# A change to a kernel

A Trainium2 kernel in raw Bass. Each change is traced through the code before it is run; then its result is given, and at the end why.

## The inputs

The reference program's inputs, by name, type and shape:

~~~text
x: float32 [384, 1024]
src: int32 [6144]
dst: int32 [6144]
edge_type_5: int32 [6144]
L0_gnn_edge_type_weights: float32 [4]
L0_gnn_wq: float32 [1024, 1024]
L0_gnn_bq: float32 [1024]
L0_gnn_wk: float32 [1024, 1024]
L0_gnn_bk: float32 [1024]
L0_gnn_wv: float32 [1024, 1024]
L0_gnn_bv: float32 [1024]
L0_gnn_wiq: float32 [1024, 1024]
L0_gnn_biq: float32 [1024]
L0_gnn_wik: float32 [1024, 1024]
L0_gnn_bik: float32 [1024]
L0_gnn_wiv: float32 [1024, 1024]
L0_gnn_biv: float32 [1024]
L0_gnn_wo: float32 [1024, 1024]
L0_gnn_bo: float32 [1024]
L0_ffn_gate_w: float32 [8, 1024]
L0_ffn_w1: float32 [8, 1024, 704]
L0_ffn_w2: float32 [8, 704, 1024]
L0_ffn_w3: float32 [8, 1024, 704]
~~~

## The kernel

This version passes the check below. Parts that the changes do not touch are left out, as marked.

~~~python
from contextlib import ExitStack
import concourse.bass as bass
from concourse import mybir
P = 128
F32 = mybir.dt.float32
F16 = mybir.dt.float16
BF16 = mybir.dt.bfloat16
I32 = mybir.dt.int32
ALU = mybir.AluOpType
ACT = mybir.ActivationFunctionType
AX = mybir.AxisListType
ds = bass.ds
W_SCALE = 64.0
W_BACK = 1.0 / W_SCALE
ABSENT = 1.0e30
EPS = 1e-5
SLOTS = 6
def gnn_moe_kernel(nc, x_d, src_d, dst_d, etype_d, etw_d, wq, bq, wk, bk, wv, bv, wiq, biq,
                   wik, bik, wiv, biv, wo, bo, gate_w, w1, w2, w3, out_d):
    N, D = x_d.shape
    T = N // P
    KD = D // P
    E = src_d.shape[0]
    NB = E // P
    DH = 64
    NE = 4
# ... lines 27 to 33 left out
    with ExitStack() as ctx:
        def sb(name, shape, dt=F32):
            return ctx.enter_context(nc.sbuf_tensor(name, shape, dt))
# ... lines 37 to 47 stand in the diff
        xn = sb("xn", [P, T, D])
        xt = [sb("xt_hi", [P, KD, N], F16), sb("xt_lo", [P, KD, N], F16)]
        proj = {n: [sb(f"{n}t_hi", [P, KD, N], F16), sb(f"{n}t_lo", [P, KD, N], F16)] for n in "qkv"}
# ... lines 51 to 58 stand in the diff
        bias = sb("bias", [P, 7, KD])
# ... lines 60 to 62 left out
        probs = [sb(f"probs{b}", [P, N]) for b in range(2)]
        pt = [[sb(f"pt_{b}_{h}", [P, T, P], F16) for h in range(2)] for b in range(2)]
        att = [sb(f"att{b}", [P, T, P]) for b in range(2)]
        negmax = sb("negmax", [P, 6])
# ... lines 67 to 73 stand in the diff
        mhalf = sb("mhalf", [P, T])
        ident = sb("ident", [P, P])
# ... lines 76 to 82 left out
        edge = sb("edge", [P, 4, NB])
# ... lines 84 to 89 stand in the diff
        val_i = sb("val_i", [P, NB], I32)
        val = sb("val", [P, NB])
        OH = 4
        oh_src = [sb(f"oh_src{i}", [P, N], BF16) for i in range(OH)]
        oh_dst = [sb(f"oh_dst{i}", [P, N], BF16) for i in range(OH)]
        esum = sb("esum", [P, T, N])
        etyp = sb("etyp", [P, T, N], I32)
        mtmp = sb("mtmp", [P, T, N])
        same = mtmp[:].rearrange("p t n -> p (t n)")
        etw = sb("etw", [P, 4])
        sp_a = sb("sp_a", [P, 4])
        sp_b = sb("sp_b", [P, 4])
        sp_c = sb("sp_c", [P, 4])
        nsoft = sb("nsoft", [P, 4])
# ... lines 104 to 113 left out
        before = sb("before", [P, NE, NE])
        after = sb("after", [P, NE, NE])
# ... lines 116 to 125 left out
        x_in = [sem(f"x_in{t}") for t in range(T)]
        edges_in = sem("edges_in")
        bias_in = sem("bias_in")
        bias_turned = sem("bias_turned")
        bias_ready = sem("bias_ready")
        etw_in = sem("etw_in")
        gate_in = sem("gate_in")
        raw_in = [sem(f"raw_in{i}") for i in range(SLOTS)]
        out_done = sem("out_done")
# ... lines 135 to 140 stand in the diff
        edges_f_ready = sem("edges_f_ready")
# ... lines 142 to 147 left out
        edges_summed = sem("edges_summed")
        mask_step = sem("mask_step")
# ... lines 150 to 158 stand in the diff
        y_split = sem("y_split")
        t3_turned = sem("t3_turned")
        t3_hi = sem("t3_hi")
        t3_split = sem("t3_split")
# ... lines 163 to 167 left out
        att_ready = sem("att_ready")
# ... lines 169 to 187 left out
        block = ctx.enter_context(nc.Block())
# ... lines 189 to 204 stand in the diff
            return f_w1(s) + 1
# ... lines 206 to 215 left out
        inner = [(wiq, "q"), (wik, "k"), (wiv, "v")]
        rows = lambda w: w.rearrange("(r p) i -> r p i", p=P)
        @block.sync
# ... lines 219 to 251 stand in the diff
                                     w[e].rearrange("(k p) c -> p k c", p=P)[:, :, col:col + HALF]
                                     ).then_inc(raw_in[slot], 16)
            for half, row in ((0, HID - HALF), (1, 0)):
                sp.dma_start(raw[5][HALF * half:HALF * (half + 1), :], w2[half, row:row + HALF, :]
                             ).then_inc(raw_in[5], 16)
            def step_loads(i, e, first):
# ... lines 258 to 260 left out
                for j, w in enumerate((w1, w3)):
                    sp.wait_ge(f_lo, f_w1(s - 2) + j + 1)
# ... lines 263 to 269 stand in the diff
                    return
                pe_, pi = (NE - 1, i - 1) if e == 0 else (e - 1, i)
                row = P * pi + (HALF if pe_ % 2 else 0)
                sp.wait_ge(f_lo, f_w2(s - 3) + 1)
# ... lines 274 to 287 left out
        def _(pool):
            steps = [0]
            def link(ins):
                steps[0] += 1
                ins.then_inc(pool_step, 1)
                pool.wait_ge(pool_step, steps[0])
# ... lines 294 to 311 left out
            pool.tensor_copy(iota[:], iota_i[:])
# ... lines 313 to 326 stand in the diff
            ins.then_inc(cwx_ready, 1)
        @block.tensor
        def _(pe):
            def turn3(c, out_bank_, srcs):
                for j in range(3):
# ... lines 332 to 354 stand in the diff
                        mm = pe.matmul(acc, w[wi][:, k, :], act[ai][:, k, :],
                                       start=(k == 0 and wi == 0 and ai == 0),
                                       stop=(k == KD - 1 and wi == 1))
                if last:
                    mm.then_inc(mm_done, 1)
# ... lines 360 to 379 left out
            for j in range(4):
                mm = pe.transpose(bank[7][:, 64 * j:64 * j + NB], edges_f[:, j, :], ident[0:NB, 0:NB])
            mm.then_inc(edges_turned, 1)
# ... lines 383 to 393 stand in the diff
                product(acc_bank[k % 2][:, 0:N], wb[k % 3], xt, range(KD), True)
# ... lines 395 to 398 left out
            per_unit = [3, 3, 3, 3, 2, 2]
# ... lines 400 to 407 stand in the diff
                    for _ in range(per_unit[k]):
# ... lines 409 to 411 left out
            def att_step(r, par, k, scores, tail, first):
                a = 6 * r + (k - 6)
                tp = 1 - par
# ... lines 415 to 422 stand in the diff
                    if k < 2:
# ... lines 424 to 426 left out
                    for n, (qi, ki) in enumerate(((0, 0), (0, 1), (1, 0))):
                        mm = pe.matmul(score_bank[k % 2][:, 0:N], q2[par][qi][lo:hi, P * t:P * (t + 1)],
                                       k2[par][ki][lo:hi, :], start=(n == 0), stop=(n == 2))
                    mm.then_inc(scored, 1)
# ... lines 431 to 438 stand in the diff
                    hh = kk // 3
                    c = turn_count(r, f"P{kk}", first) if k >= 2 else None
                    if k >= 2:
                        pe.wait_ge(t3_split, c + 1)
                    elif k == 1:
# ... lines 444 to 468 stand in the diff
                    pe.wait_ge(y_hi, 2 * r + (U_INNER + (m == 2)) if not (first and m == 0) else U_INNER - 1)
                    acc = acc_bank[(i + m) % 2][:, 0:N]
                    product(acc, wb[m], proj[n], range(0, 3), False)
                    if att_on:
                        att_step(r, 1 - i, 2 * m, True, tail, not tail)
                    product(acc, wb[m], proj[n], range(3, 6), False)
                    if att_on:
                        att_step(r, 1 - i, 2 * m + 1, True, tail, not tail)
                    product(acc, wb[m], proj[n], range(6, KD), True)
# ... lines 478 to 486 left out
                att_step(9, 0, k, False, True, False)
# ... lines 488 to 501 stand in the diff
                if r >= 1:
# ... lines 503 to 505 left out
            for k in range(KD):
                mm = pe.transpose(bank[7][:, NE * k:NE * (k + 1)], gate_n[:, P * k:P * (k + 1)], ident[0:NE, 0:NE])
# ... lines 508 to 514 stand in the diff
                for k in range(KD):
                    for xi, gi in ((0, 0), (0, 1), (1, 0)):
                        mm = pe.matmul(bank[7][:, 64 + NE * t:64 + NE * (t + 1)], xt[xi][:, k, P * t:P * (t + 1)],
# ... lines 518 to 563 left out
        def _(act):
            act.dma_start(edges_i[:, 0, :], src_d.rearrange("(b p) -> b p", p=P)).then_inc(edges_in, 16)
            act.dma_start(edges_i[:, 1, :], dst_d.rearrange("(b p) -> b p", p=P)).then_inc(edges_in, 16)
            act.dma_start(edges_i[:, 2, :], etype_d.rearrange("(b p) -> b p", p=P)).then_inc(edges_in, 16)
# ... lines 568 to 605 stand in the diff
            def att_step(r, par, k, scores, tail, first):
                a = 6 * r + (k - 6)
                tp = 1 - par
# ... lines 609 to 622 stand in the diff
                    act.activation(probs[k % 2][:], masked[k % 2][:], ACT.Exp, scale=-1.0,
                                   bias=negmax[:, k:k + 1], accum_out=rowsum[:, k:k + 1]).then_inc(prob_ready, 1)
# ... lines 625 to 635 stand in the diff
                    if m == 0:
                        y_part(it, k6, 3, biasq[:, ds(r, 1)], q2[i][0][:], None, -0.125 * W_BACK)
                    elif m == 1:
                        y_part(it, k6, 4, bias[:, 4, ds(r, 1)], k2[i][0][:], None, W_BACK)
# ... lines 640 to 643 left out
            with act.Fori(5, 8) as it:
                for i in range(2):
                    inner_phase(2 * it + (i - 8), it, i, True, True)
            for k in range(6):
# ... lines 648 to 656 stand in the diff
                    act.wait_ge(*wait)
                act.activation(wb[b][0][:].rearrange("p k c -> p (k c)"), raw[slot][:], ACT.Copy,
                               scale=W_SCALE).then_inc(f_hi, 1)
            f_part(0, w1_landed(0, 0, 0), 0, (mm_done, U_ALL - 1))
            f_part(1, w1_landed(0, 0, 1), 1, (mm_done, U_ALL))
# ... lines 662 to 669 stand in the diff
                b = par
# ... lines 671 to 693 left out
        def _(dve):
            counts = {}
            def link(ins, s):
# ... lines 697 to 730 stand in the diff
            link(dve.tensor_scalar(edges_f[:, 3, :], edges_i[:, 2, :], 0.0, 4.0, ALU.is_equal, ALU.mult), mask_step)
            link(dve.scalar_tensor_tensor(out=edges_f[:, 2, :], in0=edges_i[:, 2, :], scalar=-1.0,
                                          in1=edges_f[:, 3, :], op0=ALU.add, op1=ALU.add), mask_step)
            dve.scalar_tensor_tensor(out=edges_f[:, 3, :], in0=edges_i[:, 0, :], scalar=float(N),
                                     in1=edges_i[:, 1, :], op0=ALU.mult, op1=ALU.add).then_inc(edges_f_ready, 1)
            dve.wait_ge(etw_in, 16)
            link(dve.tensor_scalar(sp_c[:], etw[:], -1.0, None, ALU.mult), mask_step)
            dve.tensor_tensor(sp_a[:], etw[:], sp_c[:], ALU.max).then_inc(soft_a, 1)
            dve.wait_ge(edges_turned, 1)
# ... lines 740 to 752 stand in the diff
                    dve.wait_ge(mm_done, 6 * it + (k + 1))
                else:
                    dve.wait_ge(y_hi, hi_count)
                dve.tensor_scalar(y, acc_bank[k % 2][:, 0:N], scale, b, ALU.mult, ALU.add).then_inc(y_ready, 1)
# ... lines 757 to 760 left out
            def compare_keys(n):
# ... lines 762 to 764 left out
                for j in range(4):
                    b = 4 * n + j
                    ins = dve.scalar_tensor_tensor(out=same[:, P * (4 * (n % 2) + j):P * (4 * (n % 2) + j + 1)], in0=score_bank[n % 2][:, P * j:P * (j + 1)],
                                                   scalar=edge[:, 3, b:b + 1], in1=upper[:], op0=ALU.is_equal,
# ... lines 769 to 775 stand in the diff
                y_part(0, k, bias[:, n, i:i + 1], ybuf[k % 2][:], W_BACK, k + 1)
# ... lines 777 to 782 left out
            def one_hots(it, n):
# ... lines 784 to 789 left out
                dve.tensor_scalar(oh_dst[n % OH][:], iota[:], edge[:, 1, ds(b, 1)], val[:, ds(b, 1)],
                                  ALU.is_equal, ALU.mult).then_inc(oh_ready, 1)
            per_unit = [3, 3, 3, 3, 2, 2]
# ... lines 793 to 799 stand in the diff
                            dve.tensor_scalar(oh_src[n % OH][:], iota[:], edge[:, 0, b:b + 1], None, ALU.is_equal)
                            dve.tensor_scalar(oh_dst[n % OH][:], iota[:], edge[:, 1, b:b + 1], val[:, b:b + 1],
                                              ALU.is_equal, ALU.mult).then_inc(oh_ready, 1)
                        else:
                            one_hots(it, n)
                        n += 1
                    m, i = k // 2, k % 2
                    y_part(it, k, bias[:, m, ds(2 * it + i, 1)], ybuf[k % 2][:], W_BACK, 6 * it + (k + 1))
                    y_lo(6 * it + (k + 1), 6 * it + (k + 1), ybuf[k % 2][:], proj["qkv"[m]][0][:, 2 * it + i, :],
                         proj["qkv"[m]][1][:, 2 * it + i, :])
# ... lines 810 to 839 stand in the diff
                if (k == 0 and tail) or (k > 0 and scores):
                    kk = (k - 1) % 6
                    dve.wait_ge(prob_ready, a)
                    dve.reciprocal(rinv[:, kk:kk + 1], rowsum[:, kk:kk + 1]).then_inc(inv_ready, 1)
                if scores:
                    dve.tensor_tensor_reduce(out=masked[k % 2][:], in0=score_bank[k % 2][:, 0:N],
                                             in1=negmask[:, k % 3, :], scale=1.0, scalar=3.0e38, op0=ALU.add,
                                             op1=ALU.min, accum_out=negmax[:, k:k + 1]).then_inc(masked_max, 1)
# ... lines 848 to 868 stand in the diff
                    u1 = 6 * it + (k6 + 1)
                    if m == 0:
                        y_part(it, k6, biasq[:, ds(r, 1)], ybuf[0][:], -0.125 * W_BACK, 2 * r + (U_INNER + 1))
                        y_lo(u1, 2 * r + (U_INNER + 1), ybuf[0][:], q2[i][0][:], q2[i][1][:])
                    elif m == 1:
                        y_part(it, k6, bias[:, 4, ds(r, 1)], ybuf[1][:], W_BACK, 2 * r + (U_INNER + 2))
# ... lines 875 to 882 stand in the diff
                    inner_phase(2 * it + (i - 8), it, i, True, True)
# ... lines 884 to 887 left out
            def residual(r):
# ... lines 889 to 900 stand in the diff
            def f_part(f1, slot, b):
                dve.wait_ge(f_hi, f1)
                dve.scalar_tensor_tensor(out=wb[b][1][:].rearrange("p k c -> p (k c)"), in0=raw[slot][:],
# ... lines 904 to 920 stand in the diff
            link(dve.tensor_scalar(lg[:], logits, W_BACK, None, ALU.mult), route_step)
# ... lines 922 to 1001 left out
~~~

## The check

Each version is built for the chip and then run in the instruction-level simulator with its race detector on. The run must end, and the outputs must be finite and agree with the reference within bounds. A version can fail by a data race, a semaphore race, a deadlock, NaN or inf, wrong values, a read of memory that it has not written, or a refusal by the build. The simulator fills memory that was never written with NaN and refuses most reads of bytes that still belong to an earlier tile.

## Change 1, to the kernel above

~~~diff
--- before.py
+++ after.py
@@ -37,11 +37,11 @@
         def sem(name):
             return ctx.enter_context(nc.semaphore(name))
         bank = [ctx.enter_context(nc.psum_tensor(f"bank{i}", [P, 512], F32)) for i in range(8)]
-        turn_bank = bank[0:2]
         acc_bank = bank[2:4]
         score_bank = bank[4:6]
-        t3_bank = bank[6]
-        pv_bank = bank[7]
+        t3_bank = [bank[6], bank[0]]
+        pv_bank = [bank[7], bank[1]]
+        ln_bank = [bank[4], bank[5], bank[6], bank[0]]
         edge_bank = [bank[4], bank[5], bank[7]]
         out_bank = bank[2:8]
         x = sb("x", [P, T, D])
@@ -51,8 +51,8 @@
         q2 = [[sb(f"q2_{b}_{h}", [P, N], F16) for h in range(2)] for b in range(2)]
         k2 = [[sb(f"k2_{b}_{h}", [P, N], F16) for h in range(2)] for b in range(2)]
         v2 = [[sb(f"v2_{b}_{h}", [P, T, P], F16) for h in range(2)] for b in range(2)]
-        ot = [sb("ot_hi", [P, KD, N], F16), sb("ot_lo", [P, KD, N], F16)]
         raw = [sb(f"raw{i}", [P, D]) for i in range(SLOTS)]
+        wn = [[sb(f"wn{b}_{h}", [P, D], F16) for h in range(2)] for b in range(2)]
         wb = [[sb(f"w{b}_{h}", [P, KD, P], F16) for h in range(2)] for b in range(3)]
         ybuf = [sb(f"y{b}", [P, N]) for b in range(2)]
         yv = sb("yv", [P, N])
@@ -67,7 +67,7 @@
         rowsum = sb("rowsum", [P, 6])
         rinv = sb("rinv", [P, 6])
         negmask = sb("negmask", [P, T, N])
-        stats = sb("stats", [P, T, 2, 6])
+        stats = sb("stats", [P, T, KD, 6])
         mv = sb("mv", [P, T, 2])
         veps = sb("veps", [P, T])
         rstd = sb("rstd", [P, T])
@@ -84,6 +84,8 @@
         batch_i = sb("batch_i", [P, NB], I32)
         batch_e = sb("batch_e", [P, NB])
         keyb = sb("keyb", [P, NB, P])
+        ot_room = keyb[:].rearrange("p b c -> p (b c)").bitcast(F16)
+        ot = [ot_room[:, KD * N * h:KD * N * (h + 1)].rearrange("p (k n) -> p k n", k=KD) for h in range(2)]
         later = sb("later", [P, NB])
         keep = sb("keep", [P, NB])
         expo = sb("expo", [P, NB])
@@ -135,6 +137,7 @@
         consts = sem("consts")
         pool_step = sem("pool_step")
         norm_step = sem("norm_step")
+        norm2_step = sem("norm2_step")
         rstd_made = sem("rstd_made")
         xn_ready = sem("xn_ready")
         edge_step = sem("edge_step")
@@ -150,9 +153,9 @@
         mask_ready = sem("mask_ready")
         soft_a = sem("soft_a")
         soft_b = sem("soft_b")
-        w_turned = sem("w_turned")
         w_hi = sem("w_hi")
         w_lo = sem("w_lo")
+        w_in = [sem(f"w_in{b}") for b in range(3)]
         mm_done = sem("mm_done")
         y_ready = sem("y_ready")
         y_hi = sem("y_hi")
@@ -189,16 +192,23 @@
         U_INNER = 3 * KD
         U_OUT = 6 * KD
         U_ALL = 7 * KD
-        C_LN = KD
+        C_LN = 2 * T
         def c_base(r):
             return C_LN + 6 + 8 * (r - 2)
         C_OUT = c_base(9) + 2
         C_LN2 = C_OUT + KD
         def turn_count(r, what, first):
             if first:
-                return C_LN + ["V", "P0", "P1", "P2", "P3", "P4"].index(what)
-            order = ["P5", "O"] if isinstance(r, int) and r == 9 else ["V", "P5", "P0", "P1", "P2", "O", "P3", "P4"]
-            return c_base(r) + order.index(what)
+                return C_LN + turn_order(True).index(what)
+            return c_base(r) + turn_order(False, r).index(what)
+        def turn_order(first, r=None):
+            if first:
+                return ["V", "P0", "P1", "P2", "P3", "P4"]
+            if isinstance(r, int) and r == 9:
+                return ["P5", "O"]
+            return ["V", "P5", "P0", "P1", "P2", "O", "P3", "P4"]
+        def turn_parity(what, first, r=None):
+            return turn_order(first, r).index(what) % 2
         def f_w1(s):
             return 3 * s - 1 if not (isinstance(s, int) and s == 0) else 0
         def f_w3(s):
@@ -219,33 +229,35 @@
         def _(sp):
             for t in range(T):
                 sp.dma_start(x[:, t, :], x_d[P * t:P * (t + 1), :]).then_inc(x_in[t], 16)
-            for j, w in enumerate((wq, wk, wv)):
-                for i in range(2):
-                    sp.dma_start(raw[2 * j + i][:], rows(w)[i]).then_inc(raw_in[2 * j + i], 16)
-            with sp.Fori(1, 4) as it:
-                for j, w in enumerate((wq, wk, wv)):
-                    for i in range(2):
-                        s = 2 * j + i
-                        sp.wait_ge(w_turned, 12 * it + 2 * s - 10)
-                        sp.dma_start(raw[s][:], rows(w)[2 * it + i]).then_inc(raw_in[s], 16)
-            with sp.Fori(4, 8) as it:
-                for i in range(2):
-                    for j, (w, _) in enumerate(inner):
-                        s = 3 * i + j
-                        sp.wait_ge(w_turned, 12 * it + 2 * s - 10)
-                        sp.dma_start(raw[s][:], rows(w)[2 * it + (i - 8)]).then_inc(raw_in[s], 16)
-            for r in range(KD):
-                u = U_OUT + r
-                sp.wait_ge(w_turned, 2 * u - 10)
-                sp.dma_start(raw[u % SLOTS][:], rows(wo)[r]).then_inc(raw_in[u % SLOTS], 16)
+            outer = [(w, i) for w in (wq, wk, wv) for i in range(2)]
+            inner_w = [(w, i) for i in range(2) for w, _ in inner]
+            for k, (w, i) in enumerate(outer):
+                sp.dma_start(raw[k][:], rows(w)[i]).then_inc(raw_in[k], 16)
+            def turn_w(it, k, load=None):
+                sp.wait_ge(w_lo, 6 * it + (k + 1))
+                if load is not None:
+                    sp.dma_start(raw[k][:], load).then_inc(raw_in[k], 16)
+                for part in range(2):
+                    sp.dma_start_transpose(out=wb[k % 3][part][:], in_=wn[k % 2][part][:]
+                                           ).then_inc(w_in[k % 3], 16)
+            def round_(it, blocks, base):
+                for k, (w, i) in enumerate(blocks):
+                    turn_w(it, k, rows(w)[base + i])
+            round_(0, outer, 2)
+            with sp.Fori(1, 3) as it:
+                round_(it, outer, 2 * it + 2)
+            round_(3, inner_w, 0)
+            with sp.Fori(4, 7) as it:
+                round_(it, inner_w, 2 * it - 6)
+            round_(7, [(wo, i) for i in range(6)], 0)
+            for k in range(KD):
+                turn_w(8 + k // 6, k % 6, rows(wo)[6 + k] if k < 2 else None)
             def load13(slot, w, e, col):
                 dst = raw[slot][:].rearrange("p (k c) -> p k c", k=KD)
                 sp.dma_start(dst, w[e].rearrange("(k p) c -> p k c", p=P)[:, :, ds(col, P)]
                              ).then_inc(raw_in[slot], 16)
             for s in range(2):
                 for w, slot in ((w1, w1_slot[s]), (w3, w1_slot[s] + 1)):
-                    prev = {0: U_ALL - 2, 1: U_ALL - 1, 3: U_ALL - 5, 4: U_ALL - 4}[slot]
-                    sp.wait_ge(w_turned, 2 * prev + 2)
                     dst = raw[slot][:].rearrange("p (k c) -> p k c", k=KD)
                     for half, e, col in ((0, 2 * s, HID - HALF), (1, 2 * s + 1, 0)):
                         sp.dma_start(dst[:, :, HALF * half:HALF * (half + 1)],
@@ -263,7 +275,6 @@
                     load13(w1_slot[par] + j, w, e, col)
                 slot = w2_slot[1 - par]
                 if first and e == 0:
-                    sp.wait_ge(w_turned, 2 * (U_ALL - 6) + 2)
                     for half, row in ((0, HID - HALF), (1, 0)):
                         sp.dma_start(raw[slot][HALF * half:HALF * (half + 1), :],
                                      w2[2 + half, row:row + HALF, :]).then_inc(raw_in[slot], 16)
@@ -313,14 +324,17 @@
             pool.tensor_copy(batch_e[:], batch_i[:])
             link(pool.tensor_scalar(diag_w[:], ident[:], 2.0 ** (30 - 127), None, ALU.mult))
             pool.memset(negmax[:], 0.0).then_inc(consts, 1)
+            for t in range(T):
+                pool.wait_ge(norm_step, 4 * t + 4)
+                pool.tensor_tensor(rstd[:, t:t + 1], veps[:, t:t + 1], mhalf[:, t:t + 1], ALU.pow).then_inc(rstd_made, 1)
             pool.wait_ge(edge_step, 2)
             pool.tensor_copy(keyb[:, 0:24, :], edge[:, 3, 0:24].unsqueeze(2).to_broadcast([P, 24, P])
                              ).then_inc(keyb_ready, 1)
             pool.tensor_copy(keyb[:, 24:NB, :], edge[:, 3, 24:NB].unsqueeze(2).to_broadcast([P, 24, P])
                              ).then_inc(keyb_ready, 1)
-            for n in range(2):
-                pool.wait_ge(norm_step, (n + 1) * 10)
-                pool.tensor_tensor(rstd[:], veps[:], mhalf[:], ALU.pow).then_inc(rstd_made, 1)
+            for t in range(T):
+                pool.wait_ge(norm2_step, KD * T + 2 * (t + 1))
+                pool.tensor_tensor(rstd[:, t:t + 1], veps[:, t:t + 1], mhalf[:, t:t + 1], ALU.pow).then_inc(rstd_made, 1)
             pool.wait_ge(route_step, 11)
             for e in range(NE):
                 ins = pool.tensor_copy(cwx[e], cw[:, :, e].unsqueeze(2).to_broadcast([P, T, P]))
@@ -332,23 +346,17 @@
                     mm = pe.transpose(out_bank_[:, P * j:P * (j + 1)], srcs(j), ident[:])
                 mm.then_inc(t3_turned, 1)
             def layer_norm_turns(c0):
-                for t in range(T):
-                    pe.wait_ge(xn_ready, T * (1 if c0 else 0) + t + 1)
-                for k in range(KD):
-                    c = c0 + k
-                    if c >= 3:
-                        pe.wait_ge(t3_split, c - 2)
-                    turn3(c, bank[4 + k % 3], lambda j: xn[:, j, P * k:P * (k + 1)])
-            def turn_w(it, k, first=False):
-                pe.wait_ge(raw_in[k], 16 * (it + 1))
-                for half in range(2):
-                    if not first:
-                        pe.wait_ge(w_lo, 12 * it + (2 * k - 1 + half))
+                for c in range(2 * T):
+                    t, half = c // 2, c % 2
+                    pe.wait_ge(xn_ready, (T if c0 else 0) + t + 1)
+                    if c0 + c >= 4:
+                        pe.wait_ge(t3_split, c0 + c - 3)
                     for j in range(4):
-                        kk = 4 * half + j
-                        mm = pe.transpose(turn_bank[half][:, P * j:P * (j + 1)],
-                                          raw[k][:, P * kk:P * (kk + 1)], ident[:])
-                    mm.then_inc(w_turned, 1)
+                        k = 4 * half + j
+                        mm = pe.transpose(ln_bank[c % 4][:, P * j:P * (j + 1)], xn[:, t, P * k:P * (k + 1)], ident[:])
+                    mm.then_inc(t3_turned, 1)
+            def w_ready(it, k):
+                pe.wait_ge(w_in[k % 3], 64 * it + 32 * (k // 3 + 1))
             def product(acc, w, act, ks, last):
                 for k in ks:
                     for wi, ai in ((0, 0), (0, 1), (1, 0)):
@@ -383,11 +391,11 @@
             pe.wait_ge(bias_in, 16 * 7)
             pe.transpose(bank[3][:, 0:7 * KD], bias_rows[:], ident[0:7 * KD, 0:7 * KD]).then_inc(bias_turned, 1)
             layer_norm_turns(0)
-            turn_w(0, 0, first=True)
-            pe.wait_ge(t3_split, KD)
+            pe.wait_ge(t3_split, C_LN)
             for k in range(6):
-                turn_w(0 if k < 5 else 1, (k + 1) % 6)
-                pe.wait_ge(w_lo, 2 * k + 2)
+                w_ready(0, k)
+                if k == 1:
+                    pe.wait_ge(bias_ready, 1)
                 if k >= 2:
                     pe.wait_ge(y_hi, k - 1)
                     pe.wait_ge(y_ready, k - 1)
@@ -400,8 +408,7 @@
             with pe.Fori(1, 4) as it:
                 n = 0
                 for k in range(6):
-                    turn_w(it if k < 5 else it + 1, (k + 1) % 6)
-                    pe.wait_ge(w_lo, 12 * it + (2 * k + 2))
+                    w_ready(it, k)
                     pe.wait_ge(y_hi, 6 * it + (k - 1))
                     pe.wait_ge(y_ready, 6 * it + (k - 1))
                     product(acc_bank[k % 2][:, 0:N], wb[k % 3], xt, range(KD), True)
@@ -415,8 +422,8 @@
                 if k == 0 and scores:
                     c = turn_count(r, "V", first)
                     pe.wait_ge(y_ready, 3 * r + U_INNER)
-                    pe.wait_ge(t3_split, c)
-                    turn3(c, t3_bank, lambda j: yv[:, P * j:P * (j + 1)])
+                    pe.wait_ge(t3_split, c - 1)
+                    turn3(c, t3_bank[turn_parity("V", first)], lambda j: yv[:, P * j:P * (j + 1)])
                 if scores:
                     hh, t = k // 3, k % 3
                     lo, hi = DH * hh, DH * (hh + 1)
@@ -431,8 +438,8 @@
                 if (k == 0 and tail) or (k > 0 and scores):
                     c = turn_count(r, f"P{(k - 1) % 6}", first)
                     pe.wait_ge(prob_ready, a)
-                    pe.wait_ge(t3_split, c)
-                    turn3(c, t3_bank, lambda j: probs[(k - 1) % 2][:, P * j:P * (j + 1)])
+                    pe.wait_ge(t3_split, c - 1)
+                    turn3(c, t3_bank[turn_parity(f"P{(k - 1) % 6}", first, r)], lambda j: probs[(k - 1) % 2][:, P * j:P * (j + 1)])
                 if (k < 2 and tail) or (k >= 2 and scores):
                     kk = (k - 2) % 6
                     vb = v2[tp if k < 2 else par]
@@ -444,25 +451,24 @@
                         pe.wait_ge(t3_split, turn_count(r, "P5", False) + 1)
                     else:
                         pe.wait_ge(t3_split, c_base(r))
-                    if not (first and k == 2):
-                        pe.wait_ge(att_ready, a - 2)
+                    if not (first and k < 4):
+                        pe.wait_ge(att_ready, a - 3)
                     n = 0
                     for j in range(T):
                         for pi, vi in ((0, 0), (0, 1), (1, 0)):
-                            mm = pe.matmul(pv_bank[:, 0:DH], pt[k % 2][pi][:, j, :],
+                            mm = pe.matmul(pv_bank[k % 2][:, 0:DH], pt[k % 2][pi][:, j, :],
                                            vb[vi][:, j, DH * hh:DH * (hh + 1)], start=(n == 0), stop=(n == 8))
                             n += 1
                     mm.then_inc(pv_done, 1)
                 if k == 3 and tail:
                     c = turn_count(r, "O", False)
                     pe.wait_ge(att_ready, 6 * r - 6)
-                    pe.wait_ge(t3_split, c)
-                    turn3(c, t3_bank, lambda j: att[tp][:, j, :])
+                    pe.wait_ge(t3_split, c - 1)
+                    turn3(c, t3_bank[turn_parity("O", False, r)], lambda j: att[tp][:, j, :])
             def inner_phase(r, it, i, first, att_on, tail):
                 for m, n in enumerate("qkv"):
                     k6 = 3 * i + m
-                    turn_w(it if k6 < 5 else it + 1, (k6 + 1) % 6)
-                    pe.wait_ge(w_lo, 12 * it + (2 * k6 + 2))
+                    w_ready(it, k6)
                     if first:
                         pe.wait_ge(y_split, U_INNER - 4 + 2 * m)
                     pe.wait_ge(y_ready, 6 * it + (k6 - 1))
@@ -488,14 +494,12 @@
             def out_turn(r):
                 c = C_OUT + r
                 pe.wait_ge(y_ready, U_OUT + r + 1)
-                pe.wait_ge(t3_split, c)
-                turn3(c, t3_bank, lambda j: ybuf[r % 2][:, P * j:P * (j + 1)])
+                pe.wait_ge(t3_split, c - 1)
+                turn3(c, t3_bank[r % 2], lambda j: ybuf[r % 2][:, P * j:P * (j + 1)])
             pe.wait_ge(t3_split, C_OUT)
             for r in range(KD):
                 u = U_OUT + r
-                if r < KD - 1:
-                    turn_w((u + 1) // 6, (u + 1) % 6)
-                pe.wait_ge(w_lo, 2 * u + 2)
+                w_ready(u // 6, u % 6)
                 pe.wait_ge(y_ready, u - 1)
                 acc = acc_bank[u % 2][:, 0:N]
                 product(acc, wb[u % 3], ot, range(4), False)
@@ -508,7 +512,7 @@
             mm.then_inc(gate_turned, 1)
             out_turn(KD - 1)
             layer_norm_turns(C_LN2)
-            pe.wait_ge(t3_split, C_LN2 + KD)
+            pe.wait_ge(t3_split, C_LN2 + C_LN)
             pe.wait_ge(gate_split, 1)
             for t in range(T):
                 n = 0
@@ -568,38 +572,40 @@
             act.dma_start(etw[:], etw_d.partition_broadcast(P)).then_inc(etw_in, 16)
             for n, b in enumerate((bq, bk, bv, biq, bik, biv, bo)):
                 act.dma_start(bias_rows[KD * n:KD * (n + 1), :], b.rearrange("(r p) -> r p", p=P)).then_inc(bias_in, 16)
-            def split_turn(c, hi_count, src, dst):
-                act.wait_ge(t3_turned, c + 1)
-                act.activation(dst, src[:, 0:N], ACT.Copy).then_inc(t3_hi, 1)
-            def w_halves(it, k, b, wait_mm):
-                for half in range(2):
-                    if half == 0 and wait_mm is not None:
-                        act.wait_ge(mm_done, wait_mm)
-                    act.wait_ge(w_turned, 12 * it + (2 * k + half + 1))
-                    act.activation(wb[b][0][:, 4 * half:4 * half + 4, :],
-                                   turn_bank[half][:].rearrange("p (k c) -> p k c", k=4), ACT.Copy,
-                                   scale=W_SCALE).then_inc(w_hi, 1)
+            def layer_norm_hi(c0):
+                for c in range(2 * T):
+                    t, half = c // 2, c % 2
+                    act.wait_ge(t3_turned, c0 + c + 1)
+                    act.activation(xt[0][:, 4 * half:4 * half + 4, P * t:P * (t + 1)],
+                                   ln_bank[c % 4][:].rearrange("p (k c) -> p k c", k=4), ACT.Copy).then_inc(t3_hi, 1)
+            def w_part(it, k):
+                act.wait_ge(raw_in[k], 16 * (it + 1))
+                if not (isinstance(it, int) and 6 * it + k < 2):
+                    p, j = (it, k - 2) if k >= 2 else (it - 1, k + 4)
+                    act.wait_ge(w_in[j % 3], 64 * p + 32 * (j // 3 + 1))
+                if not (isinstance(it, int) and 6 * it + k < 3):
+                    act.wait_ge(mm_done, 6 * it + (k - 2))
+                act.activation(wn[k % 2][0][:], raw[k][:], ACT.Copy, scale=W_SCALE).then_inc(w_hi, 1)
+            def w_ahead(it, k):
+                w_part(it if k < 4 else it + 1, (k + 2) % 6)
             act.wait_ge(soft_a, 1)
             act.activation(sp_b[:], sp_a[:], ACT.Exp, scale=-1.0).then_inc(soft_b, 1)
             act.wait_ge(soft_b, 1)
             act.activation(sp_c[:], sp_b[:], ACT.Ln, bias=1.0).then_inc(soft_b, 1)
-            for k in range(KD):
-                split_turn(k, k, bank[4 + k % 3], xt[0][:, k, :])
-            w_halves(0, 0, 0, None)
+            w_part(0, 0)
+            layer_norm_hi(0)
+            w_part(0, 1)
             def y_part(it, k, n, b, dst, count, scale):
                 act.wait_ge(mm_done, 6 * it + (k + 1))
                 act.activation(dst, acc_bank[k % 2][:, 0:N], ACT.Identity, bias=b, scale=scale).then_inc(y_hi, 1)
             act.wait_ge(bias_ready, 1)
             for k in range(6):
-                if k < 5:
-                    w_halves(0, k + 1, (k + 1) % 3, k - 1 if k >= 2 else None)
-                else:
-                    w_halves(1, 0, 0, k - 1)
+                w_ahead(0, k)
                 n, i = k // 2, k % 2
                 y_part(0, k, n, bias[:, n, i:i + 1], proj["qkv"[n]][0][:, i, :], k + 1, W_BACK)
             with act.Fori(1, 4) as it:
                 for k in range(6):
-                    w_halves(it if k < 5 else it + 1, (k + 1) % 6, (k + 1) % 3, 6 * it + (k - 1))
+                    w_ahead(it, k)
                     n, i = k // 2, k % 2
                     y_part(it, k, n, bias[:, n, ds(2 * it + i, 1)], proj["qkv"[n]][0][:, 2 * it + i, :],
                            6 * it + (k + 1), W_BACK)
@@ -609,14 +615,14 @@
                 if k == 0 and scores:
                     c = turn_count(r, "V", first)
                     act.wait_ge(t3_turned, c + 1)
-                    act.activation(v2[par][0][:].rearrange("p t c -> p (t c)"), t3_bank[:, 0:N],
+                    act.activation(v2[par][0][:].rearrange("p t c -> p (t c)"), t3_bank[turn_parity("V", first)][:, 0:N],
                                    ACT.Copy).then_inc(t3_hi, 1)
                 if (k == 0 and tail) or (k > 0 and scores):
                     c = turn_count(r, f"P{(k - 1) % 6}", first)
                     if not (first and k < 3):
                         act.wait_ge(pv_done, a - 2)
                     act.wait_ge(t3_turned, c + 1)
-                    act.activation(pt[k % 2 ^ 1][0][:].rearrange("p t c -> p (t c)"), t3_bank[:, 0:N],
+                    act.activation(pt[k % 2 ^ 1][0][:].rearrange("p t c -> p (t c)"), t3_bank[turn_parity(f"P{(k - 1) % 6}", first, r)][:, 0:N],
                                    ACT.Copy).then_inc(t3_hi, 1)
                 if scores:
                     act.wait_ge(masked_max, a + 1)
@@ -625,11 +631,11 @@
                 if k == 3 and tail:
                     c = turn_count(r, "O", False)
                     act.wait_ge(t3_turned, c + 1)
-                    act.activation(ot[0][:, r - 2, :], t3_bank[:, 0:N], ACT.Copy).then_inc(t3_hi, 1)
+                    act.activation(ot[0][:, r - 2, :], t3_bank[turn_parity("O", False, r)][:, 0:N], ACT.Copy).then_inc(t3_hi, 1)
             def inner_phase(r, it, i, att_on, tail):
                 for m in range(3):
                     k6 = 3 * i + m
-                    w_halves(it if k6 < 5 else it + 1, (k6 + 1) % 6, (m + 1) % 3, 6 * it + (k6 - 1))
+                    w_ahead(it, k6)
                     if att_on:
                         att_step(r, 1 - i, 2 * m, True, tail, not tail)
                         att_step(r, 1 - i, 2 * m + 1, True, tail, not tail)
@@ -648,9 +654,8 @@
                 att_step(8, 1, k, True, True, False)
             for k in range(4):
                 att_step(9, 0, k, False, True, False)
-            for r in range(KD - 1):
-                u = U_OUT + r + 1
-                w_halves(u // 6, u % 6, u % 3, u - 2)
+            for r in range(2, KD):
+                w_part((U_OUT + r) // 6, (U_OUT + r) % 6)
             def f_part(slot, landed, b, wait):
                 act.wait_ge(raw_in[slot], landed)
                 if wait is not None:
@@ -662,8 +667,7 @@
             act.wait_ge(gate_turned, 1)
             act.activation(gt[0][:].rearrange("p k e -> p (k e)"), bank[7][:, 0:NE * KD], ACT.Copy,
                            scale=W_SCALE).then_inc(gate_hi, 1)
-            for k in range(KD):
-                split_turn(C_LN2 + k, 0, bank[4 + k % 3], xt[0][:, k, :])
+            layer_norm_hi(C_LN2)
             act.wait_ge(route_step, 3)
             act.activation(pr[:], lg[:], ACT.Exp).then_inc(route_exp, 1)
             def step(s, s_half, par, nxt):
@@ -697,34 +701,35 @@
                 counts[s] = counts.get(s, 0) + 1
                 ins.then_inc(s, 1)
                 dve.wait_ge(s, counts[s])
-            def layer_norm(n, wait_x):
-                for t in range(T):
-                    if wait_x:
-                        dve.wait_ge(x_in[t], 16)
-                    for h in range(2):
-                        counts[norm_step] = counts.get(norm_step, 0) + 1
-                        dve.bn_stats(stats[:, t, h, :], x[:, t, 512 * h:512 * (h + 1)]).then_inc(norm_step, 1)
-                dve.wait_ge(norm_step, 10 * n + 6)
-                for t in range(T):
-                    dve.bn_aggr(mv[:, t, :], stats[:, t].rearrange("p h s -> p (h s)")).then_inc(norm_step, 1)
-                dve.wait_ge(norm_step, 10 * n + 9)
-                dve.tensor_scalar(veps[:], mv[:, :, 1], EPS, None, ALU.add).then_inc(norm_step, 1)
-                counts[norm_step] = 10 * (n + 1)
-                dve.wait_ge(rstd_made, n + 1)
-                for t in range(T):
-                    dve.tensor_scalar(xn[:, t, :], x[:, t, :], mv[:, t, 0:1], rstd[:, t:t + 1],
-                                      ALU.subtract, ALU.mult).then_inc(xn_ready, 1)
+            def var_of(t, n, chunks, step, base):
+                dve.bn_aggr(mv[:, t, :], stats[:, t, 0:chunks].rearrange("p h s -> p (h s)")).then_inc(step, 1)
+                dve.wait_ge(step, base + 1)
+                dve.tensor_scalar(veps[:, t:t + 1], mv[:, t, 1:2], EPS, None, ALU.add).then_inc(step, 1)
+            def norm1_stats(t):
+                dve.wait_ge(x_in[t], 16)
+                for h in range(2):
+                    dve.bn_stats(stats[:, t, h, :], x[:, t, 512 * h:512 * (h + 1)]).then_inc(norm_step, 1)
+                dve.wait_ge(norm_step, 4 * t + 2)
+                var_of(t, 1, 2, norm_step, 4 * t + 2)
+            def normed(n, t):
+                dve.wait_ge(rstd_made, T * (n - 1) + t + 1)
+                dve.tensor_scalar(xn[:, t, :], x[:, t, :], mv[:, t, 0:1], rstd[:, t:t + 1],
+                                  ALU.subtract, ALU.mult).then_inc(xn_ready, 1)
+            def layer_norm_lo(c0, hi0):
+                for c in range(2 * T):
+                    t, half = c // 2, c % 2
+                    part = (slice(None), slice(4 * half, 4 * half + 4), slice(P * t, P * (t + 1)))
+                    lo_of_turn(c0 + c, hi0 + c + 1, ln_bank[c % 4][:].rearrange("p (k c) -> p k c", k=4),
+                               xt[0][part], xt[1][part])
             def lo_of_turn(c, hi_count, src, hi_part, lo_part):
                 dve.wait_ge(t3_hi, hi_count)
                 dve.tensor_tensor(lo_part, src, hi_part, ALU.subtract).then_inc(t3_split, 1)
-            def w_halves(it, k, b):
-                for half in range(2):
-                    dve.wait_ge(w_hi, 12 * it + (2 * k + half + 1))
-                    part = slice(4 * half, 4 * half + 4)
-                    dve.scalar_tensor_tensor(out=wb[b][1][:, part, :],
-                                             in0=turn_bank[half][:].rearrange("p (k c) -> p k c", k=4),
-                                             scalar=W_SCALE, in1=wb[b][0][:, part, :],
-                                             op0=ALU.mult, op1=ALU.subtract).then_inc(w_lo, 1)
+            def w_part(it, k):
+                dve.wait_ge(w_hi, 6 * it + (k + 1))
+                dve.scalar_tensor_tensor(out=wn[k % 2][1][:], in0=raw[k][:], scalar=W_SCALE, in1=wn[k % 2][0][:],
+                                         op0=ALU.mult, op1=ALU.subtract).then_inc(w_lo, 1)
+            def w_ahead(it, k):
+                w_part(it if k < 4 else it + 1, (k + 2) % 6)
             dve.wait_ge(edges_in, 48)
             dve.tensor_copy(edges_f[:, 0, :], edges_i[:, 0, :])
             dve.tensor_copy(edges_f[:, 1, :], edges_i[:, 1, :])
@@ -740,13 +745,18 @@
             dve.tensor_copy(edge[:, 3, :], bank[7][:, 192:192 + NB]).then_inc(edge_step, 1)
             dve.tensor_copy(edge[:, 0:3, :], bank[7][:, 0:192].rearrange("p (j b) -> p j b", j=3)[:, :, 0:NB]
                             ).then_inc(edge_step, 1)
+            norm1_stats(0)
+            norm1_stats(1)
+            normed(1, 0)
+            norm1_stats(2)
+            normed(1, 1)
+            w_part(0, 0)
+            normed(1, 2)
+            layer_norm_lo(0, 0)
+            w_part(0, 1)
             dve.wait_ge(bias_turned, 1)
             dve.tensor_copy(bias[:].rearrange("p n r -> p (n r)"), bank[3][:, 0:7 * KD]).then_inc(bias_ready, 1)
             dve.wait_ge(bias_ready, 1)
-            layer_norm(0, True)
-            for k in range(KD):
-                lo_of_turn(k, k + 1, bank[4 + k % 3][:, 0:N], xt[0][:, k, :], xt[1][:, k, :])
-            w_halves(0, 0, 0)
             link(dve.tensor_scalar(biasq[:], bias[:, 3, :], -0.125, None, ALU.mult), mask_step)
             def y_part(it, k, b, y, scale, hi_count=None):
                 if hi_count is None:
@@ -769,7 +779,7 @@
                                                    op1=ALU.mult, accum_out=later[:, b:b + 1])
                 ins.then_inc(keys_compared, 1)
             for k in range(6):
-                w_halves(0 if k < 5 else 1, (k + 1) % 6, (k + 1) % 3)
+                w_ahead(0, k)
                 compare_keys(2 * k)
                 compare_keys(2 * k + 1)
                 n, i = k // 2, k % 2
@@ -793,7 +803,7 @@
             def round_(it, static):
                 n = 0
                 for k in range(6):
-                    w_halves(it if k < 5 else it + 1, (k + 1) % 6, (k + 1) % 3)
+                    w_ahead(it, k)
                     for _ in range(per_unit[k]):
                         if static and n < OH:
                             b = n
@@ -810,30 +820,30 @@
             round_(1, True)
             with dve.Fori(2, 4) as it:
                 round_(it, False)
-            def read_edge_sums():
-                dve.wait_ge(edges_summed, 1)
-                for t in range(T):
-                    ins = dve.tensor_copy(esum[:, t, :], edge_bank[t][:, 0:N])
-                link(ins, mask_step)
-                dve.wait_ge(soft_b, 2)
-                link(dve.scalar_tensor_tensor(out=nsoft[:], in0=etw[:], scalar=0.0, in1=sp_c[:],
-                                              op0=ALU.max, op1=ALU.add), mask_step)
-                link(dve.tensor_scalar(nsoft[:], nsoft[:], -1.0, None, ALU.mult), mask_step)
-                flat = lambda a: a[:].rearrange("p t n -> p (t n)")
-                link(dve.tensor_scalar(flat(etyp), flat(esum).bitcast(I32), 23, 3,
-                                       ALU.logical_shift_right, ALU.bitwise_and), mask_step)
-                link(dve.tensor_scalar(flat(negmask), flat(esum), 0.0, ABSENT, ALU.is_le, ALU.mult), mask_step)
+            def mask_tile(t):
+                if t == 0:
+                    dve.wait_ge(edges_summed, 1)
+                    dve.wait_ge(soft_b, 2)
+                    link(dve.scalar_tensor_tensor(out=nsoft[:], in0=etw[:], scalar=0.0, in1=sp_c[:],
+                                                  op0=ALU.max, op1=ALU.add), mask_step)
+                    link(dve.tensor_scalar(nsoft[:], nsoft[:], -1.0, None, ALU.mult), mask_step)
+                nm, es, et = negmask[:, t, :], esum[:, t, :], etyp[:, t, :]
+                link(dve.tensor_copy(es, edge_bank[t][:, 0:N]), mask_step)
+                link(dve.tensor_scalar(et, es.bitcast(I32), 23, 3, ALU.logical_shift_right, ALU.bitwise_and),
+                     mask_step)
+                link(dve.tensor_scalar(nm, es, 0.0, ABSENT, ALU.is_le, ALU.mult), mask_step)
                 for k in range(4):
-                    link(dve.tensor_scalar(flat(mtmp), flat(etyp), float(k), nsoft[:, k:k + 1],
+                    link(dve.tensor_scalar(mtmp[:, k % T, :], et, float(k), nsoft[:, k:k + 1],
                                            ALU.is_equal, ALU.mult), mask_step)
-                    link(dve.tensor_tensor(flat(negmask), flat(negmask), flat(mtmp), ALU.add), mask_step)
-                dve.tensor_scalar(negmax[:], negmax[:], 1.0, None, ALU.mult).then_inc(mask_ready, 1)
+                    link(dve.tensor_tensor(nm, nm, mtmp[:, k % T, :], ALU.add), mask_step)
+                if t == T - 1:
+                    dve.tensor_scalar(negmax[:], negmax[:], 1.0, None, ALU.mult).then_inc(mask_ready, 1)
             def att_step(r, par, k, scores, tail, first):
                 a = 6 * r + (k - 6)
                 tp = 1 - par
                 if k == 0 and scores:
                     c = turn_count(r, "V", first)
-                    lo_of_turn(c, c + 1, t3_bank[:, 0:N], v2[par][0][:].rearrange("p t c -> p (t c)"),
+                    lo_of_turn(c, c + 1, t3_bank[turn_parity("V", first)][:, 0:N], v2[par][0][:].rearrange("p t c -> p (t c)"),
                                v2[par][1][:].rearrange("p t c -> p (t c)"))
                 if scores:
                     dve.wait_ge(scored, a + 1)
@@ -848,21 +858,23 @@
                 if (k == 0 and tail) or (k > 0 and scores):
                     c = turn_count(r, f"P{(k - 1) % 6}", first)
                     b = k % 2 ^ 1
-                    lo_of_turn(c, c + 1, t3_bank[:, 0:N], pt[b][0][:].rearrange("p t c -> p (t c)"),
+                    lo_of_turn(c, c + 1, t3_bank[turn_parity(f"P{(k - 1) % 6}", first, r)][:, 0:N], pt[b][0][:].rearrange("p t c -> p (t c)"),
                                pt[b][1][:].rearrange("p t c -> p (t c)"))
                 if (k < 2 and tail) or (k >= 2 and scores):
                     kk = (k - 2) % 6
                     dve.wait_ge(pv_done, a - 1)
                     dve.wait_ge(inv_ready, a - 1)
                     dve.tensor_scalar(att[tp if k < 2 else par][:, kk % 3, DH * (kk // 3):DH * (kk // 3 + 1)],
-                                      pv_bank[:, 0:DH], rinv[:, kk:kk + 1], None, ALU.mult).then_inc(att_ready, 1)
+                                      pv_bank[k % 2][:, 0:DH], rinv[:, kk:kk + 1], None, ALU.mult).then_inc(att_ready, 1)
                 if k == 3 and tail:
                     c = turn_count(r, "O", False)
-                    lo_of_turn(c, c + 1, t3_bank[:, 0:N], ot[0][:, r - 2, :], ot[1][:, r - 2, :])
-            def inner_phase(r, it, i, att_on, tail):
+                    lo_of_turn(c, c + 1, t3_bank[turn_parity("O", False, r)][:, 0:N], ot[0][:, r - 2, :], ot[1][:, r - 2, :])
+            def inner_phase(r, it, i, att_on, tail, decode=False):
                 for m in range(3):
                     k6 = 3 * i + m
-                    w_halves(it if k6 < 5 else it + 1, (k6 + 1) % 6, (m + 1) % 3)
+                    w_ahead(it, k6)
+                    if decode:
+                        mask_tile(m)
                     if att_on:
                         att_step(r, 1 - i, 2 * m, True, tail, not tail)
                         att_step(r, 1 - i, 2 * m + 1, True, tail, not tail)
@@ -875,8 +887,7 @@
                         y_lo(u1, 2 * r + (U_INNER + 2), ybuf[1][:], k2[i][0][:], k2[i][1][:])
                     else:
                         y_part(it, k6, bias[:, 5, ds(r, 1)], yv[:], W_BACK)
-            inner_phase(0, 4, 0, False, False)
-            read_edge_sums()
+            inner_phase(0, 4, 0, False, False, decode=True)
             inner_phase(1, 4, 1, True, False)
             with dve.Fori(5, 8) as it:
                 for i in range(2):
@@ -889,12 +900,15 @@
                 c = C_OUT + r
                 dve.wait_ge(t3_turned, c + 1)
                 part = x[:, :, P * r:P * (r + 1)]
-                dve.tensor_tensor(part, t3_bank[:, 0:N].rearrange("p (t c) -> p t c", t=T), part,
+                dve.tensor_tensor(part, t3_bank[r % 2][:, 0:N].rearrange("p (t c) -> p t c", t=T), part,
                                   ALU.add).then_inc(t3_split, 1)
+                dve.wait_ge(t3_split, c + 1)
+                for t in range(T):
+                    dve.bn_stats(stats[:, t, r, :], x[:, t, P * r:P * (r + 1)]).then_inc(norm2_step, 1)
             for r in range(KD):
                 u = U_OUT + r
-                if r < KD - 1:
-                    w_halves((u + 1) // 6, (u + 1) % 6, (u + 1) % 3)
+                if r < KD - 2:
+                    w_part((u + 2) // 6, (u + 2) % 6)
                 if r >= 1:
                     residual(r - 1)
                 y_part(u // 6, u % 6, bias[:, 6, r:r + 1], ybuf[r % 2][:], W_BACK)
@@ -904,17 +918,18 @@
                                          scalar=W_SCALE, in1=wb[b][0][:].rearrange("p k c -> p (k c)"),
                                          op0=ALU.mult, op1=ALU.subtract).then_inc(f_lo, 1)
             residual(KD - 1)
-            dve.wait_ge(t3_split, C_LN2)
-            f_part(1, 0, 0)
-            f_part(2, 1, 1)
+            dve.wait_ge(norm2_step, KD * T)
+            for t in range(T):
+                var_of(t, 2, KD, norm2_step, KD * T + 2 * t)
+            for t in range(T):
+                normed(2, t)
             dve.wait_ge(gate_hi, 1)
             dve.scalar_tensor_tensor(out=gt[1][:].rearrange("p k e -> p (k e)"), in0=bank[7][:, 0:NE * KD],
                                      scalar=W_SCALE, in1=gt[0][:].rearrange("p k e -> p (k e)"),
                                      op0=ALU.mult, op1=ALU.subtract).then_inc(gate_split, 1)
-            layer_norm(1, False)
-            for k in range(KD):
-                c = C_LN2 + k
-                lo_of_turn(c, c + 1 - KD, bank[4 + k % 3][:, 0:N], xt[0][:, k, :], xt[1][:, k, :])
+            f_part(1, 0, 0)
+            layer_norm_lo(C_LN2, C_LN2 - KD)
+            f_part(2, 1, 1)
             dve.wait_ge(logits_done, 1)
             logits = bank[7][:, 64:64 + T * NE].rearrange("p (t e) -> p t e", e=NE)
             spread = lambda a: a.unsqueeze(2).to_broadcast([P, T, NE])
~~~

### Trace

1. Hunks in order.
   - `turn_bank` goes; `t3_bank` becomes bank 6/0, `pv_bank` 7/1, `ln_bank` 4/5/6/0.
   - `ot` moves into `keyb`; `wn` (4 x [P, D] F16) is added; `stats` widens to KD chunks.
   - Semaphores: `norm2_step` and `w_in[3]` are added, `w_turned` goes. `C_LN` becomes 6; `turn_order` and `turn_parity` are added.
   - SP: weights are turned by `dma_start_transpose` from `wn` to `wb`; the `w_turned` waits go, two before FFN loads among them.
   - Pool: `pow` runs per tile, on `norm_step` and `norm2_step`.
   - PE: layer-norm turns go by (t, half); `w_ready`; t3 and pv waits are one looser.
   - ACT: `w_part`, `layer_norm_hi`, parity banks.
   - DVE: split norm, `w_part`, `mask_tile`, `bn_stats` in `residual`, reordered tail.

2. Space and names. `ot` frees 2·8·384·2 = 12288 bytes per partition; `wn` takes 4·1024·2 = 8192, and `stats` grows from 144 to 576. The total falls. `keyb` has 48·128 fp32 = 12288 F16 elements, and `ot` needs 2·3072 = 6144. No printed line after the change names `turn_bank`; unseen lines are not guessed at.

3. Does `ot` overwrite live keys? `keyb` feeds the key comparison, which ends in units 0 to 5. The first `ot` write is at r = 2, `ot[0][:, r - 2, :]`, after `t3_turned` from a PE turn that follows those units on the in-order PE. Ordered.

4. Turn counts. Layer norm gives 6, the first attention 6, seven rounds of 8 give 56, then 2: C_OUT = 6+6+56+2 = 70, C_LN2 = 78. `t3_hi` skips the 8 out turns, so its base is 70 = `C_LN2 - KD`.

5. Does the looser `t3_split >= c - 1` still protect a bank? It says turn c-2 is split. Parities run V 0, P0 1, …, P4 1 in the first order; the next order starts V 0 and has 8 entries, ending P4 1; r = 9 starts P5 0, O 1; out turns start 0. Parity alternates everywhere, so turn c-2 is the bank's last user, but for the first V and P0, whose banks layer-norm turns 2 and 3 used last. ACT's read is covered too, since DVE's split waits on `t3_hi`.

6. Layer-norm banks. First pass: c = 4 reuses bank 4 with `t3_split >= 1`. Second pass: c = 2 takes bank 6 with `t3_split >= 77`, so turn 76 (r = 6, bank 6) is read; c = 3 takes bank 0 with 78, so turn 77 is read. Banks 4 and 5 were idle since attention, which `t3_split >= C_OUT` closed.

7. pv banks. At r = 1, a = k. Step k = 4 uses bank 7 again after k = 2 (pv number 1) and waits `att_ready >= a - 3 = 1`, the read of that result. k = 5 waits 2. Six steps per round keep parity. `pt` reuse rests on ACT's `pv_done >= a - 2`, not on the loosened wait.

8. Weight path, unit 0: `raw_in[0] >= 16`, `w_hi` 1, `w_lo` 1, then SP reloads `raw[0]` (ACT and DVE have both read it) and issues two transposes, 32 on `w_in[0]`. PE waits 32. Unit 3 (it 0, k 3): ACT waits `w_in[1] >= 32` (unit 1, same `wn[1]`) and `mm_done >= 1` (unit 0, same `wb[0]`). Unit 26 (it 4, k 2): `w_in[0] >= 64·4+32 = 288`, that is unit 24, and `mm_done >= 24`, units 0 to 23. Unit 55 (it 9, k 1): p = 8, j = 5, `w_in[2] >= 576`, `mm_done >= 53`. SP inherits the mm wait through `w_hi` and `w_lo`.

9. Can one `w_in` count be met by a mixture? The next pair on that semaphore, unit u+3, is issued only after product u, which itself waited for the full 32. So no mixture. The Trainium skill's DMA page asks that transposes from different streams be serialized; all of these are on SP, one stream, F16, 128 partitions, into SBUF. The tensors allocated before `wb` in the printed lines are large multiples of 32 bytes. What output shape the builder wants of a [128, 1024] transpose the Trainium skill does not say; [P, KD, P] is the blockwise reading that gives `wb[p, k, c] = w[c, 128k + p]`.

10. Loads. Round 0 loads rows 2+i for round 1; it = 2 loads 6+i; round 3 loads inner rows 0 and 1; it = 6 loads inner 6+i; round 7 loads `wo` 0..5; the tail loads 6 and 7. Slots 0 and 1 get ten loads, the others nine, matching slot u % 6. The deleted FFN waits are closed by SP's last `w_lo >= 56`: every `raw` slot has been read.

11. Is there a cycle? ACT's `w_ahead` at unit u needs `mm_done` u, the product before, and `w_in` of unit u, whose `w_lo` came two units earlier. PE's product u needs `w_in` of u, and results of unit u-2. DVE makes unit u+2's lo part before its attention steps of u. In the out phase DVE stops at r = 5 (unit 55), ACT's r = 2..7 likewise. No cycle.

12. Start. `norm_step` runs 4t+2, +3, +4, and Pool waits 4t+4. DVE's `w_part(0, 0)` waits only for ACT's first part, which precedes `layer_norm_hi`. PE's product 0 is in bank 2; k = 1 takes bank 3 and waits `bias_ready`. That `mhalf` is filled before Pool's `pow` lies in lines left out.

13. Second norm. `residual` waits `t3_split >= c + 1` before `bn_stats` reads x; 24 increments, then 26, 28, 30 meet Pool's waits. `normed(2, t)` waits `rstd_made >= 4, 5, 6`. `bn_aggr` gets eight equal chunks.

14. Masks. `mask_tile(0)` waits `edges_summed` and `soft_b`; each dependent step is linked; `mask_ready` follows t = 2, before the r = 1 scores on DVE. PE's wait before first writing banks 4 and 5 is in omitted lines; its meaning, all tiles copied, is unchanged.

15. Tail. ACT does both FFN hi parts, then the gate, then the norm turns. DVE's new order needs only `gate_hi`, `f_hi` and `t3_hi`, none of which depends on DVE's delayed `f_part`.

16. Weighing. No fault was found. The riskiest new access is ACT's overwrite of `wn[k % 2]` while a transpose may still read it; `act.wait_ge(w_in[j % 3], 64 * p + 32 * (j // 3 + 1))` closes it. What remains is the builder's taking of the F16 bitcast view and of the three-dimensional transpose output. The forecast is a pass.

Verdict before the run: it passes the check (chance of passing: 77 in 100).

### Result

The version passed the check.

## Why change 1 passed

A near version failed with a data race:

~~~text
PsumBankConflict: PSUM bank conflict (core 0): PE WRITE(bank3) and the earlier DVE READ(bank3) both use PSUM bank 3, partitions 0-31, and nothing orders them: the earlier instruction is DVE instruction #33 and engine PE is only synchronized with DVE instructions through #32.
Prior Instruction I-3785 : DVE TensorCopy wait:S[bias_turned]>=1 out=[dt.float32@bias_set:[[56, 128], [1, 56]]] in=[dt.float32@bank3_set:[[512, 128], [1, 56]]]  update:S[bias_ready]++1
[cut]
~~~

From that version to this one:

~~~diff
--- before.py
+++ after.py
@@ -395,4 +395,6 @@
             for k in range(6):
                 w_ready(0, k)
+                if k == 1:
+                    pe.wait_ge(bias_ready, 1)
                 if k >= 2:
                     pe.wait_ge(y_hi, k - 1)
~~~

The bias table passes through `bank[3]`, which is `acc_bank[1]`. PE transposes into it, and DVE's `dve.tensor_copy(bias...` reads it and raises `bias_ready`.

Before the change, that copy stood ahead of `layer_norm(0, True)` on DVE. PE's `pe.wait_ge(t3_split, KD)`, met only by later DVE instructions, therefore covered it.

The change moves the copy behind `w_part(0, 1)`. Product 0 writes bank 2. Product 1 writes bank 3, and its `w_ready(0, 1)` reaches DVE only through `w_in[1]`, SP and `w_lo >= 2`, the result of `w_part(0, 1)`, one step before the copy. The added `if k == 1: pe.wait_ge(bias_ready, 1)` supplies the missing order.

The near version lacks just those two lines. Its message names a PE write of bank3 against the DVE copy that updates `bias_ready` (#33), with PE synchronized only through #32, likely the lo half of `w_part(0, 1)`. The Trainium skill's PSUM page gives the rule: two engines on one bank and quadrant at once raise a collision, so the bank needs a semaphore guard.

On a chip. No chip run of this version is shown, and a pass in the simulator leaves that open.

The trace in hindsight. Step 12 decided it: "k = 1 takes bank 3 and waits `bias_ready`". Step 16 ranked the `wn` overwrite as riskiest, while the near version shows the thinner margin at bank 3.

One step is false. Step 15 says DVE's new order "needs only `gate_hi`, `f_hi` and `t3_hi`"; it also waits on `norm2_step` and `rstd_made`, which step 13 had already traced.

Step 3 rests on left-out lines, since no printed line after the fill reads `keyb`. So do step 12 for `mhalf` and step 14 for PE's mask wait. The pass settles the build's doubts in steps 9 and 16: the transpose output shape and the F16 bitcast view were accepted.

To carry over. When a change moves a PSUM read later on its engine, recheck the next writer of that bank: a wait on an earlier instruction of the reading engine no longer covers the read, so the writer needs a wait that covers the read itself or a later compute instruction or drain of that engine.
